# A change to a kernel

A Trainium2 kernel in Tile. Each change is traced through the code before it is run; then its result is given, and at the end why.

## The inputs

From the reference program:

~~~python
kernel_name = 'mk_flamingo_gated_d4_seqx_r4_c39a11'
~~~

The reference program's inputs, by name, type and shape:

~~~text
x: float32 [2, 1024, 256]
ctx_1024: float32 [2, 77, 256]
g_xattn: float32 [4]
g_ffn: float32 [4]
L0_ffn_w_gate: float32 [704, 256]
L0_ffn_w_up: float32 [704, 256]
L0_ffn_w_down: float32 [256, 704]
L1_xattn_Wq: float32 [256, 256]
L1_xattn_bq: float32 [256]
L1_xattn_Wk: float32 [256, 256]
L1_xattn_bk: float32 [256]
L1_xattn_Wv: float32 [256, 256]
L1_xattn_bv: float32 [256]
L1_xattn_We: float32 [256, 256]
L1_xattn_be: float32 [256]
L1_ffn_W1: float32 [256, 1024]
L1_ffn_b1: float32 [1024]
L1_ffn_W2: float32 [1024, 256]
L1_ffn_b2: float32 [256]
L2_xattn_ln_gamma: float32 [256]
L2_xattn_ln_beta: float32 [256]
L2_xattn_w_q: float32 [256, 1024]
L2_xattn_w_kv: float32 [256, 2048]
L2_xattn_w_out: float32 [1024, 256]
L2_xattn_b_out: float32 [256]
L2_xattn_gate: float32 [1]
L2_ffn_kernel: float32 [256, 256]
L2_ffn_bias: float32 [256]
L2_ffn_a: float32 [256, 16]
L2_ffn_b: float32 [16, 256]
L3_xattn_Wq: float32 [256, 256]
L3_xattn_bq: float32 [256]
L3_xattn_Wk: float32 [256, 256]
L3_xattn_bk: float32 [256]
L3_xattn_Wv: float32 [256, 256]
L3_xattn_bv: float32 [256]
L3_xattn_Wo: float32 [256, 256]
L3_xattn_bo: float32 [256]
L3_ffn_gate_w: float32 [16, 256]
L3_ffn_w_gate: float32 [16, 256, 128]
L3_ffn_w_up: float32 [16, 256, 128]
L3_ffn_w_down: float32 [16, 128, 256]
L3_ffn_sw_gate: float32 [256, 128]
L3_ffn_sw_up: float32 [256, 128]
L3_ffn_sw_down: float32 [128, 256]
~~~

## The kernel

This version passes the check below. Parts that the changes do not touch are left out, as marked.

~~~python
import heapq
import math
from collections import deque
from contextlib import ExitStack
import numpy as np
import concourse.bacc as bacc
import concourse.bass as bass
import concourse.tile as tile
from concourse import mybir
from concourse.bass_utils import run_bass_kernel_spmd
F32 = mybir.dt.float32
F16 = mybir.dt.float16
# ... lines 13 to 16 left out
PSUM = bass.MemoryType.PSUM
DRAM = bass.MemoryType.DRAM
P = 128
D = 256
S = 77
NU = 8
NT = 2
CH = NT * P
NB = 2
NHEAD = 16
NK = NHEAD * S
NC = 10
NE = 17
SX = 16.0
SC = 64.0
SW = 16.0
SQ = 64.0
SP = 4096.0
SV = 64.0
SO = 64.0
# ... lines 37 to 45 stand in the diff
PE_T = [8, 4, 0, 0, 0, 0, 0, 0]
PE_P = 8
QW = "pp"
QPE = {1: 0, 3: 0}
# ... lines 50 to 56 stand in the diff
    lo, hi = j * P, min((j + 1) * P, NK)
    return hi - lo, lo // S, (hi - 1) // S - lo // S + 1
class Buf:
    def __init__(self, raw):
        self.raw = raw
    def v(self, *dims, dt=F32):
        n = int(np.prod(dims))
        r = self.raw[:, :n * 2].bitcast(F32) if dt == F32 else self.raw[:, :n]
        names = "abcde"[:len(dims)]
        if len(dims) == 1:
            return r
# ... lines 68 to 75 stand in the diff
    def __init__(self):
        self.nc = bacc.Bacc("TRN2", target_bir_lowering=False, num_devices=1)
        self.ops = []
        self.places = {}
        self.bufs = []
        self.seen = {}
        self.tasks = []
        self.roots = {}
        self.gates = {}
    def task(self, label, *needs):
        at = {t[1]: i for i, t in enumerate(self.tasks)}
        self.tasks.append((len(self.tasks), label, [at[n] for n in needs if n in at]))
# ... lines 88 to 95 left out
        cols, dt = BUFFERS[cls][0], F32 if cls == "ps" else F16
# ... lines 97 to 100 left out
    def region(self, x):
# ... lines 102 to 109 left out
        if on_chip:
# ... lines 111 to 113 left out
            hi = lo + sum(s * (c - 1) for s, c in dims[1:]) + 1
            return name, buf, (x.offset // row, x.offset // row + n, lo * size, hi * size)
        return name, buf, (0, 1, x.offset * size, (x.offset + sum(s * (c - 1) for s, c in dims) + 1) * size)
    def note(self, engine, name, a, k):
        aps = [x for x in list(a) + list(k.values()) if hasattr(x, "tensor")]
        outs, ins = aps[:1], aps[1:]
        if "accum_out" in k:
# ... lines 121 to 130 stand in the diff
            for r in rs:
                if r is None:
                    continue
                p0, p1, lo, hi = r[2]
# ... lines 135 to 138 left out
        for rs, w in ((ins, False), (outs, True)):
# ... lines 140 to 164 left out
        elif label in GATE:
            op.pred[self.gates[GATE[label]]] = 0.0
        roots.append(i)
    def solve(self):
        ops = self.ops
# ... lines 170 to 172 left out
        key = [bias(self.tasks[op.task][1]) - r for op, r in zip(ops, rest)]
        best = None
        self.ends = []
        for _ in range(ROUNDS):
# ... lines 177 to 184 stand in the diff
        ops = self.ops
        begin = [0.0] * len(ops)
        at = [op.t + op.lat for op in ops]
        left = [len(op.succ) for op in ops]
        ready = {e: [] for e in ENGINES}
        idle = dict.fromkeys(ENGINES, 0.0)
        events = [(op.lat, i) for i, op in enumerate(ops) if not op.succ]
# ... lines 192 to 209 left out
    def forward(self, key):
        ops = self.ops
        n = len(ops)
        left = [len(op.pred) for op in ops]
        at = [0.0] * n
# ... lines 215 to 224 left out
        for i, op in enumerate(ops):
# ... lines 226 to 234 left out
            for b in op.bufs:
                c, task = self.bufs[b]
                if last[b] == i and c not in shared:
                    live[task, c].discard(b)
        turn = {c: deque(q) for c, q in turn.items()}
# ... lines 240 to 255 stand in the diff
            have = {d: len(f) for d, f in free.items()}
            have[c] -= 1
            held[task][c] += 1
            ended = set()
            def ends(t):
                if t in ended or not todo[t]:
                    return True
                if not all(ends(u) for u in self.tasks[t][2]):
                    return False
                if any(claim[t][d] - held[t][d] > have[d] for d in claim[t]):
                    return False
                for d, h in held[t].items():
                    have[d] += h
                ended.add(t)
                return True
            open_ = {t for t in range(len(self.tasks)) if any(held[t].values())}
            while open_:
                now = {t for t in open_ if ends(t)}
                if not now:
                    break
                open_ -= now
            held[task][c] -= 1
# ... lines 278 to 302 stand in the diff
                    heapq.heappush(ready[ops[i].engine], key[i])
                elif kind == 1:
                    again = False
                    for b in ops[i].bufs:
# ... lines 307 to 314 left out
                    if again:
                        for j in stuck:
                            heapq.heappush(ready[ops[j].engine], key[j])
                        stuck = []
            for e in ENGINES:
                while ready[e] and idle[e] <= now:
# ... lines 321 to 327 stand in the diff
                        c, task = self.bufs[b]
# ... lines 329 to 335 stand in the diff
                        stuck = []
                    start[i] = now
# ... lines 338 to 352 stand in the diff
                    for j in op.succ:
                        left[j] -= 1
                        at[j] = max(at[j], now + ops[j].pred[i] + (late if e == "tensor" or ops[j].pred[i] > op.t else 0.0))
                        if not left[j]:
                            heapq.heappush(events, (at[j], 0, j))
        if done < n:
            raise AssertionError(f"stuck: {({c: len(f) for c, f in free.items()}, most, sorted({(self.tasks[ops[i].task][1], self.bufs[b][0]) for i in stuck for b in ops[i].bufs if b not in place}))}")
        return end, place, start
def cost(engine, name, outs, ins, k, psum):
    size = lambda x: int(np.prod(x.shape[1:]))
# ... lines 363 to 371 stand in the diff
        fast = name in ("tensor_scalar", "tensor_copy") and not psum
        half = 0.5 if fast and all(x.dtype == F16 for x in outs + ins if size(x) > 1) else 1.0
        return 69.0 + 60.0 * per_row + n * (6.25 if name == "reciprocal" else 0.52 * half if fast else 1.04), 127.0, 0.0
    if engine == "scalar":
        return (52.0 if psum else 94.0) + 93.0 * (per_row + ("accum_out" in k)) + n * 0.833, 150.0, 0.0
    if engine == "gpsimd":
        if name == "memset":
            return 35.0 + n * 0.83, 90.0, 0.0
        if name == "tensor_tensor":
            each = 1.665 if any(len(x.ap) > 1 and list(x.ap)[-1][0] == 0 for x in ins) else 1.88 if any(x.dtype == F16 for x in ins) else 2.1
            return (630.0 if ALU.pow in k.values() or n <= 2 else 149.0 + n * each), 75.0, 0.0
# ... lines 383 to 392 stand in the diff
        self.build, self.name = build, name
# ... lines 394 to 397 left out
class Builder:
    def __init__(self, ins, plan, pools=None, tc=None, out=None):
        self.ins = ins
        self.out = out
        self.plan = plan
        self.tc = tc
        self.real = tc.nc if tc else None
        self.pools = pools
        self.nc = self
        self.calls = []
        self.made = 0
        self.drams = 0
        for e in ENGINES:
            setattr(self, e, Engine(self, e))
        if pools:
            const, psum, _ = pools
            self.raw = {}
            for cls, (cols, m) in BUFFERS.items():
                pool, dt = (psum, F32) if cls == "ps" else (const, F16)
                self.raw[cls] = [Buf(pool.tile([P, cols], dt, name=f"w_{cls}{i}")) for i in range(m)]
# ... lines 418 to 429 left out
    def tile(self, shape, dt, name):
        return self.pools[0].tile(shape, dt, name=name) if self.pools else self.plan.tensor(shape, dt, True)
    def dram(self, shape, dt, name):
        self.drams += 1
        return self.pools[2].tile(shape, dt, name=f"{name}_{self.drams}") if self.pools else self.plan.tensor(shape, dt, False)
    def get(self, cls):
        if not self.pools:
            return self.plan.buf(cls)
        self.made += 1
        return self.raw[cls][self.plan.place[self.made - 1]]
    def small(self, *dims):
        return self.get("s" if int(np.prod(dims)) <= 16 else "q").v(*dims)
    def mm(self, o, l, r, start, stop):
        self.nc.tensor.matmul(o, l, r, start=start, stop=stop, skip_group_check=True)
# ... lines 444 to 448 left out
    def split(self, src, hi, lo, scale=1.0, eng="v"):
        if scale != 1.0 and eng == "p":
            self.nc.scalar.activation(src, src, AF.Copy, scale=float(scale))
            scale = 1.0
        self.nc.scalar.activation(hi, src, AF.Copy, scale=float(scale))
        if scale != 1.0:
            self.nc.vector.scalar_tensor_tensor(lo, src, float(scale), hi, ALU.mult, ALU.subtract)
        else:
            self.eng(eng).tensor_tensor(lo, src, hi, ALU.subtract)
    def split_ps(self, ps, hi, lo, quarter=False):
        r = ps.shape[0]
        take = self.minus4I if quarter else self.minusI
        copy = lambda o: self.nc.scalar.activation(o, ps, AF.Copy, scale=0.25 if quarter else 1.0)
        copy(hi)
        self.mm(ps, take[:r, :r], hi, False, True)
        copy(lo)
# ... lines 465 to 467 left out
    def eng(self, e):
        return self.nc.gpsimd if e == "p" else self.nc.vector
    def pool_mult(self, o, a, b):
        self.nc.gpsimd.tensor_tensor(o, a, b, ALU.mult)
# ... lines 472 to 476 left out
    def setup(self):
# ... lines 478 to 481 left out
        for c, n in ((0, 1), (1, 3), (4, 4)):
# ... lines 483 to 485 left out
            if c == 0:
                self.ctxT = self.tile([P, 2, NB, S], F32, name="ctxT")
                nc.sync.dma_start(self.ctxT, self.ins["ctxT"].rearrange("(k p) (b s) -> p k b s", p=P, b=NB))
                cb = self.get("m")
                cn = cb.v(NB, D)
# ... lines 491 to 497 stand in the diff
        self.minusI = self.tile([P, P], F16, name="minusI")
        nc.scalar.activation(self.minusI, self.ident, AF.Copy, scale=-1.0)
        self.minus4I = self.tile([P, P], F16, name="minus4I")
        nc.scalar.activation(self.minus4I, self.ident, AF.Copy, scale=-4.0)
# ... lines 502 to 513 left out
    def scaled_gate(self, i, scale, j=None):
# ... lines 515 to 520 left out
    def load(self, src, *dims):
        n = int(np.prod(dims))
        b = self.get("m" if n <= 512 else "h")
# ... lines 524 to 540 stand in the diff
        h = self.get("m")
        t, hi = b.v(n)[p], h.v(n, dt=F16)[p]
        nc.sync.dma_start(t, self.ins[name].partition_broadcast(2))
        nc.vector.tensor_scalar(t, t, float(scale), None, ALU.mult)
        nc.scalar.copy(hi, t)
        nc.vector.scalar_tensor_tensor(dst, hi, self.masks[p, 2 + 3 * NC:3 + 3 * NC], t, ALU.mult, ALU.add)
    def bias_tile(self, name, n, scale):
# ... lines 548 to 554 stand in the diff
        for t in range(NT):
            nc.vector.bn_stats(st[:, t, :], src[:, t, :])
            nc.vector.bn_aggr(mv[:, t, :], st[:, t, :])
        rs = self.small(NT)
        a, b = (1.0 + EPS, EPS * EPS) if twice else (1.0, EPS)
        self.eng(SMALL).tensor_scalar(rs, mv[:, :, 1], a / (SX * SX), b / (SX * SX), ALU.mult, ALU.add)
# ... lines 561 to 567 stand in the diff
            nm = self.small(NT)
# ... lines 569 to 575 stand in the diff
            ps = self.get("ps").raw
            self.pe_T(ps, [src[:, t, k, :] for k in range(2) for t in range(NT)])
            hi, lo = (xT[:, q].rearrange("p k n -> p (k n)") for q in range(2))
            self.split_ps(ps, hi, lo)
        else:
            xhl = self.get("m").v(2, 2, NT, P, dt=F16)
# ... lines 582 to 594 stand in the diff
    def l0_attn_prep(self):
        self.g0 = self.scaled_gate(0, 1.0 / SC)
    def l0_attn(self, c):
        nc = self.nc
        b = c // 4
        xh, xl = self.normT(0, c)
# ... lines 601 to 607 left out
        eb = self.get("m")
        pe = eb.v(NT, S)
        su = self.small(NT)
# ... lines 611 to 635 left out
        rs = self.small(44)[:, :nb]
# ... lines 637 to 640 left out
        nc.scalar.activation(e, v, AF.Abs, scale=2.0 ** 22)
# ... lines 642 to 658 left out
    def quant_one(self, v, nb, scale, e, gain=1.0, eng="p"):
# ... lines 660 to 673 left out
        src = self.ins["l0_gu"].rearrange("(i p) d -> p i d", p=P)
# ... lines 675 to 685 left out
        src = self.ins["l0_down"].rearrange("(i p) d -> p i d", p=P)
# ... lines 687 to 699 left out
        sb = self.get("m")
        xs = sb.v(NT, D)
# ... lines 702 to 749 left out
    def ha_prep(self, L, gate, region):
        n = f"l{L}_"
        w = {"ks": {}, "v": {}, "v0": {}}
        rb = self.get(region)
        w["region"], w["at"] = rb, 0
        def take(cols):
            w["at"] += cols
            return rb.raw[:, w["at"] - cols:w["at"]]
        def wsplit(name, biased=False):
            sb, st = self.wload(name)
# ... lines 760 to 766 stand in the diff
        setattr(self, f"ha{L}", w)
        w["wq"] = wsplit(n + "wq", True)
        w["we"] = wsplit(n + "we")
        w["be"] = self.bias_tile(n + "be", D, SO * SW)
        w["g"] = self.scaled_gate(gate, 1.0 / (SO * SW))
        bk = self.tile([P, 2], F32, name=f"bk{L}")
# ... lines 773 to 775 left out
    def ha_prep_b(self, L, b):
# ... lines 777 to 780 left out
        wb, wk = self.wload(n + "wk")
        pb = self.get("ps")
        ps = pb.raw
        db = self.get("m")
        kt = db.v(2, S)
        for f in range(2):
            pv = ps[:, f * S:(f + 1) * S]
            for k in range(2):
                self.mm(pv, wk[:, k, f * P:(f + 1) * P], self.ctxT[:, k, b, :], k == 0, k == 1)
            nc.scalar.activation(kt[:, f, :], pv, AF.Identity, bias=w["bk"][:, f:f + 1], scale=SQ)
        khl = self.get("m").v(2, 2, S, dt=F16)
        self.split(kt, khl[:, 0], khl[:, 1])
# ... lines 793 to 800 stand in the diff
        w["ks"][b] = ks
        wb, wv = self.wload(n + "wv")
        bv = self.get("m").v(D)[:S]
        nc.sync.dma_start(bv, self.ins[n + "bv"].partition_broadcast(S))
        ps = self.get("ps").raw[:S, :D]
# ... lines 806 to 828 left out
    def softmax_part(self, sc, nh, scale, shift=0.0, by_head=False, sums=None):
# ... lines 830 to 833 left out
        eb = self.get("m")
# ... lines 835 to 843 left out
        nc.scalar.activation(pe, pe, AF.Exp, scale=scale)
# ... lines 845 to 849 left out
        phl = b.v(2, NC * P, dt=F16)
# ... lines 851 to 858 left out
    def ha(self, L, c):
# ... lines 860 to 862 left out
        xh, xl = self.normT(2 * L, c, True)
        qd = self.dram([2, D, CH], F16, "qd")
        pb = self.get("ps")
        ps = pb.raw
# ... lines 867 to 871 left out
        qhl = qb.v(2, 2, CH, dt=F16)
        hi, lo = (qhl[:, q].rearrange("p f n -> p (f n)") for q in range(2))
        if QPE[L]:
# ... lines 875 to 886 stand in the diff
            tt = slice(t * P, (t + 1) * P)
            hb, phl = self.probs_tile(0.0)
            for i, (j0, nj) in enumerate(((0, 3), (3, 3), (6, 2))):
                pb = self.get("ps")
                sc = pb.raw
                for j in range(j0, j0 + nj):
                    o = sc[:, (j - j0) * 2 * S:(j - j0 + 1) * 2 * S]
# ... lines 894 to 900 stand in the diff
            v = w["v"]
            for j in range(NC):
                r, h0, nh = chunk_heads(j)
                oc = o[:, 17 * h0:17 * (h0 + nh)]
# ... lines 905 to 914 left out
            eb = self.get("m")
# ... lines 916 to 922 stand in the diff
        ps = self.get("ps").raw
# ... lines 924 to 928 left out
    def l1_ffn_prep(self):
        self.g3 = self.scaled_gate(5, 1.0 / (SX * SW * SW))
        self.r3 = self.get("R3")
        r3 = self.r3.raw
# ... lines 933 to 949 stand in the diff
        hb = self.get("b")
        lb = self.get("b")
        hh, hl = hb.v(8, CH, dt=F16), lb.v(8, CH, dt=F16)
        for f in range(0, 8, 2):
            pb = self.get("ps")
# ... lines 955 to 962 left out
        ps = self.get("ps").raw
# ... lines 964 to 969 left out
    def l2_attn_prep(self):
        nc = self.nc
        self.g4 = self.scaled_gate(2, 1.0 / (SP * SC), 8)
        self.aff = (self.tile([P, D], F32, name="gamma"), self.tile([P, D], F32, name="beta"))
# ... lines 974 to 1058 stand in the diff
            for i, (h0, nh) in enumerate(((0, 6), (6, 6), (12, 4))):
                pb = self.get("ps")
                sc = pb.raw[:, :nh * S]
                self.mm3(sc, [((xh[:, k, tt], xl[:, k, tt]), (A[0][:, k, h0:h0 + nh, :], A[1][:, k, h0:h0 + nh, :])) for k in range(2)])
                su = self.small(6)[:, :nh]
                scale = 0.125 / (SX * SW)
                eb, pe = self.softmax_part(sc, nh, scale, 0.0, BY_HEAD[2][i], su)
# ... lines 1066 to 1074 stand in the diff
            rows = lambda j: min(P, NK + 1 - j * P)
            self.mm3(o[:, :D], [((ph[:rows(j), j, :], pl[:rows(j), j, :]), (Bm[0][:rows(j), j, :], Bm[1][:rows(j), j, :])) for j in range(NC)])
            self.residual(c, o[:, :D], self.g4, t)
    def l2_ffn_prep(self):
        nc = self.nc
        kb, kv = self.load(self.ins["l2_kernel"].rearrange("(k p) n -> p k n", p=P), 2, D)
        st = kb.v(2 * D)
        mx = self.small(1)
        nc.vector.tensor_reduce(mx, st, AX.X, ALU.max, apply_absolute_value=True)
# ... lines 1084 to 1086 left out
        rs = self.small(1)
# ... lines 1088 to 1096 left out
        sb, sa = self.load(self.ins["l2_a"].rearrange("(k p) r -> p k r", p=P), 2, 16)
# ... lines 1098 to 1101 left out
        sb = bb.v(D)[:96]
# ... lines 1103 to 1111 left out
        xh, xl = self.normT(5, c)
        pb = self.get("ps")
        ps = pb.raw
# ... lines 1115 to 1124 left out
        ps = self.get("ps").raw
# ... lines 1126 to 1131 left out
    def moe_prep(self):
# ... lines 1133 to 1142 left out
        pb = self.get("ps")
        pt = pb.raw
        for k in range(2):
# ... lines 1146 to 1152 stand in the diff
                raw = rb.raw[:, i * 1536:(i + 1) * 1536]
                hi, lo = raw[:, :768], raw[:, 768:]
                gb, _ = self.load(self.ins["l3_gu"][e].rearrange("(k p) n -> p k n", p=P), 2, D)
                self.split(gb.v(512), hi[:, :512], lo[:, :512], SW, WLO["m"])
# ... lines 1157 to 1163 left out
    def moe(self, c):
        nc = self.nc
        sb = self.get("m")
        xs = sb.v(NT, D)
        self.norm(7, self.x[c], xs)
        ss = self.small(NT)
        qb = self.get("m")
# ... lines 1171 to 1177 stand in the diff
            tt = slice(t * P, (t + 1) * P)
            self.mm3(ps[:, 16 * t:16 * t + 16], [((xh[:, k, tt], xl[:, k, tt]), (self.rw[0][:, k, :], self.rw[1][:, k, :])) for k in range(2)])
        lg = self.small(NT, 16)
        nc.vector.tensor_tensor(lg, ps[:, :NT * 16].rearrange("p (t e) -> p t e", t=NT), ss.unsqueeze(2).to_broadcast([P, NT, 16]), ALU.mult)
        nc.scalar.activation(lg, lg, AF.Exp, scale=-1.0 / SW)
# ... lines 1183 to 1189 left out
        su = self.small(NT)
# ... lines 1191 to 1194 left out
        pb = self.get("ps")
# ... lines 1196 to 1205 left out
        for e0 in range(0, NE, 2):
# ... lines 1207 to 1225 left out
            else:
                nc.vector.scalar_tensor_tensor(s, s, 1.0, banks[0][1], ALU.add, ALU.mult)
# ... lines 1228 to 1234 stand in the diff
                    tt = slice(i * CH + t * P, i * CH + (t + 1) * P)
                    self.mm3(acc[:, t * D:(t + 1) * D], [((hhl[:, 0, tt], hhl[:, 1, tt]), (dh, dl))], start=(e0 + i == 0 and t == 0), stop=(e0 + i == NE - 1))
        self.residual(c, acc, self.g7)
        nc.sync.dma_start(self.ov[c], self.x[c])
KEEP_ORDER = True
# ... lines 1240 to 1246 stand in the diff
    return 1e3 * (BIAS[int(label[1])] if label[0] == "u" else PREP.get(label, 0))
def program(k, start=0, stop=8):
# ... lines 1249 to 1261 left out
        late = [p for p in preps[s] if p[0] == "a2b1"]
# ... lines 1263 to 1276 left out
def build(tc, ins, out, stop=8, start=0):
    plan = Plan()
    like = {n: plan.nc.dram_tensor(n, list(a.shape), a.dtype, kind="ExternalInput").ap() for n, a in ins.items()}
    program(Builder(like, plan, out=plan.nc.dram_tensor("out", list(out.shape), F32, kind="ExternalOutput").ap()), start, stop)
    plan.solve()
    with ExitStack() as ctx:
        const = ctx.enter_context(tc.tile_pool(name="const", bufs=1))
        psum = ctx.enter_context(tc.tile_pool(name="psum", bufs=1, space=PSUM))
        dram = ctx.enter_context(tc.tile_pool(name="dram", bufs=1, space=DRAM))
        k = Builder(ins, plan, (const, psum, dram), tc, out)
# ... lines 1287 to 1302 stand in the diff
    a = consts()
    a["x"] = c(i["x"].reshape(2048, D))
    a["ctx"] = c(i["ctx_1024"])
    a["ctxT"] = c(i["ctx_1024"].reshape(NB * S, D).T)
# ... lines 1307 to 1324 stand in the diff
    a["l2_gamma"], a["l2_beta"] = c(i["L2_xattn_ln_gamma"]), c(i["L2_xattn_ln_beta"])
    a["l2_bout"] = c(i["L2_xattn_b_out"])
    a["l2_wqT"] = c(i["L2_xattn_w_q"].T)
# ... lines 1328 to 1336 left out
def kernel(**inputs):
    nc = bacc.Bacc("TRN2", target_bir_lowering=False, num_devices=1)
    arrays = {f"in_{k}_dram": v for k, v in layout(inputs).items()}
    ins = {k[3:-5]: nc.dram_tensor(k, v.shape, mybir.dt.from_np(v.dtype), kind="ExternalInput").ap() for k, v in arrays.items()}
# ... lines 1341 to 1345 left out
~~~

## The check

Each version is built for the chip and then run in the instruction-level simulator with its race detector on. The run must end, and the outputs must be finite and agree with the reference within bounds. A version can fail by a data race, a semaphore race, a deadlock, NaN or inf, wrong values, a read of memory that it has not written, or a refusal by the build. The simulator fills memory that was never written with NaN and refuses most reads of bytes that still belong to an earlier tile. Tile gives a tile its slot at its first write; tiles of one tag take their slots in the order in which the code first writes them, while other ready work may be reordered; a deadlock over slots is found when the kernel is built.

## Change 1, to the kernel above

~~~diff
--- before.py
+++ after.py
@@ -37,9 +37,11 @@
 SH = 8.0
 EPS = 1e-5
 BUFFERS = {"m": (1024, 23), "h": (1408, 3), "b": (2560, 7), "s": (32, 32), "q": (88, 14), "ps": (512, 8),
-           "R1": (8704, 1), "R2": (7096, 1), "R3": (9216, 1), "R4": (10048, 1), "R5": (7096, 1)}
-PLO = "vpp"
-MLO = "p"
+           "R1": (8704, 1), "R2": (7096, 1), "R3": (8192, 1), "R4": (10048, 1), "R5": (7096, 1)}
+PLO = {1: "vpp", 2: "ppp", 3: "vpp"}
+PNORM = "ppp"
+OLO = {1: "pp", 3: "pp"}
+MLO = "ppppppppp"
 WLO = {"h": "p", "f": "p", "m": "p"}
 SILU = ("vpv", "vpv")
 QMUL = "ppp"
@@ -50,7 +52,8 @@
 VLO = "v"
 VMUL = "vv"
 SMALL = "v"
-XLO = "pp"
+XLO = ["pp"] * 8
+AFFINE = "vvvvvvvv"
 NORM = "aaavvvvv"
 BY_HEAD = {1: (1, 1, 1), 2: (1, 1, 1), 3: (0, 0, 0)}
 def chunk_heads(j):
@@ -68,8 +71,8 @@
         pat = f"p ({' '.join(names)}) -> p {' '.join(names)}"
         return r.rearrange(pat, **dict(zip(names[:-1], dims[:-1])))
 class Op:
-    def __init__(self, engine, t, lat, dma, bufs):
-        self.engine, self.t, self.lat, self.dma, self.bufs = engine, t, lat, dma, bufs
+    def __init__(self, engine, t, lat, load, bufs):
+        self.engine, self.t, self.lat, self.load, self.bufs = engine, t, lat, load, bufs
         self.pred = {}
         self.succ = []
 class Plan:
@@ -121,10 +124,10 @@
             ins = [x for x in ins if x is not k["accum_out"]]
             outs = outs + [k["accum_out"]]
         psum = [self.places.get(x.tensor.name, (0, None))[1] for x in aps]
-        t, lat, dma = cost(engine, name, outs, ins, k, any(b is not None and self.bufs[b][0] == "ps" for b in psum))
+        t, lat, load = cost(engine, name, outs, ins, k, any(b is not None and self.bufs[b][0] == "ps" for b in psum))
         outs = [self.region(x) for x in outs]
         ins = [self.region(x) for x in ins]
-        op = Op(engine, t, lat, dma, {r[1] for r in outs + ins if r and r[1] is not None})
+        op = Op(engine, t, lat, load, {r[1] for r in outs + ins if r and r[1] is not None})
         op.task = len(self.tasks) - 1
         i = len(self.ops)
         for rs, w in ((ins, False), (outs, True)):
@@ -177,8 +180,11 @@
             plan = self.forward([(k, i) for i, k in enumerate(key)])
             self.ends.append(plan[0])
             if best is None or plan[0] < best[0]:
-                best = plan
+                best, best_key = plan, key
             key = self.backward(plan[2])
+        if SHIFT:
+            best = self.forward([(k + 100.0 * SHIFT[op.task], i) for i, (k, op) in enumerate(zip(best_key, ops))])
+            self.ends.append(best[0])
         self.end, self.place, self.start = best
         self.order = sorted(range(len(ops)), key=lambda i: (self.start[i], i))
     def backward(self, start):
@@ -240,16 +246,11 @@
         most = {c: max(t[c] for t in claim) for c in BUFFERS}
         free = {c: deque(range(m)) for c, (_, m) in BUFFERS.items()}
         held = [dict.fromkeys(BUFFERS, 0) for _ in self.tasks]
-        asked = {c: {} for c in BUFFERS}
-        def allowed(b, i):
+        def allowed(b):
             c, task = self.bufs[b]
-            asked[c].pop(i, None)
             if turn[c if c in shared else (c, task)][0] != b:
                 return False
             if not free[c]:
-                asked[c][i] = key[i]
-                return False
-            if strict and RESERVE and sum(k < key[i] for k in asked[c].values()) >= len(free[c]):
                 return False
             if c in shared or len(free[c]) > most[c]:
                 return True
@@ -278,25 +279,18 @@
             return not open_
         place = {}
         stuck = []
-        strict = True
         ready = {e: [] for e in ENGINES}
         idle = {e: 0.0 for e in ENGINES}
         dma_idle = 0.0
-        warm = 3600.0
+        tick, columns, warm = 0, 0.0, False
         start = [None] * n
         events = [(0.0, 0, i) for i in range(n) if not left[i]]
         heapq.heapify(events)
         now = 0.0
         end = 0.0
         done = 0
-        while events or strict and stuck:
-            strict = bool(events)
-            if strict:
-                now = events[0][0]
-            else:
-                for j in stuck:
-                    heapq.heappush(ready[ops[j].engine], key[j])
-                stuck = []
+        while events:
+            now = events[0][0]
             while events and events[0][0] <= now:
                 _, kind, i = heapq.heappop(events)
                 if kind == 0:
@@ -321,7 +315,7 @@
                     i = heapq.heappop(ready[e])[1]
                     op = ops[i]
                     want = [b for b in op.bufs if b not in place]
-                    if not all(allowed(b, i) for b in want):
+                    if not all(allowed(b) for b in want):
                         stuck.append(i)
                         continue
                     for b in want:
@@ -329,7 +323,6 @@
                         place[b] = free[c].popleft()
                         turn[c if c in shared else (c, task)].popleft()
                         held[task][c] += 1
-                        asked[c].pop(i, None)
                     if want and stuck:
                         for j in stuck:
                             heapq.heappush(ready[ops[j].engine], key[j])
@@ -338,15 +331,17 @@
                     done += 1
                     t = op.t
                     if e == "tensor":
-                        if now > idle[e] + 3400.0:
-                            warm = now + 3600.0
-                        if now < warm:
+                        if int(now / TICK) > tick:
+                            warm = int(now / TICK) == tick + 1 and columns >= 3060.0
+                            tick, columns = int(now / TICK), 0.0
+                        columns += op.load
+                        if not warm:
                             t *= 2.0
                     idle[e] = now + t
                     late = t - op.t
-                    if op.dma:
+                    if e == "sync":
                         late = max(0.0, dma_idle - now - 1100.0)
-                        dma_idle = now + 1100.0 + late + op.dma
+                        dma_idle = now + 1100.0 + late + op.load
                     heapq.heappush(events, (idle[e], 2, i))
                     heapq.heappush(events, (now + op.t + op.lat + late, 1, i))
                     end = max(end, now + op.t + op.lat + late)
@@ -363,9 +358,12 @@
     n = size(outs[0])
     per_row = sum(size(x) == 1 and i > 0 for i, x in enumerate(ins))
     if engine == "tensor":
+        rows = ins[0].shape[0] / P
         if k.get("is_transpose") or name == "transpose":
-            return 2.0 + n * 0.835, 196.0, 0.0
-        return 2.0 + (max(220.0, n * 1.67) if ins[0].dtype == F32 else max(24.0, n * 0.417)), 196.0, 0.0
+            return 2.0 + n * 0.835, 196.0, 2 * n * rows
+        if ins[0].dtype == F32:
+            return 2.0 + max(220.0, n * 1.67), 196.0, 3 * n * rows
+        return 2.0 + max(24.0, n * 0.417), 196.0, n * rows
     if engine == "vector":
         if name in ("tensor_reduce", "bn_stats"):
             n = size(ins[0])
@@ -383,10 +381,11 @@
         return 155.0 + n * (4.0 if n < 100 else 3.3), 75.0, 0.0
     moved = int(np.prod(outs[0].shape)) * (4 if outs[0].dtype == F32 else 2)
     if k.get("transpose"):
-        return max(1175.0, 348.0 + moved / 128 * 0.4375), 1860.0, 0.0
+        return max(1175.0, 348.0 + moved / 128 * 0.4375), 1860.0, moved / 128 * 0.4375
     row = min(outs[0].shape[-1], ins[0].shape[-1]) * (4 if outs[0].dtype == F32 else 2)
     dma = moved / (360.0 if row >= 512 else 180.0)
-    return 475.0, 1530.0 + dma, dma
+    return 650.0 if len(outs[0].shape) > 3 else 475.0, 1530.0 + dma, dma
+TICK = 10240.0 / 3.0
 ENGINES = ("sync", "tensor", "vector", "scalar", "gpsimd")
 class Engine:
     def __init__(self, build, name):
@@ -491,7 +490,7 @@
                 nc.sync.dma_start(cn[:S], self.ins["ctx"].rearrange("b s d -> s b d"))
                 self.ident = self.tile([P, P], F32, name="ident")
                 nc.sync.dma_start(self.ident, self.ins["c_ident"])
-                self.masks = self.tile([P, 3 + 3 * NC], F32, name="masks")
+                self.masks = self.tile([P, 4 + 3 * NC], F32, name="masks")
                 nc.sync.dma_start(self.masks, self.ins["c_masks"])
                 gv = self.tile([P, 9], F32, name="gv")
                 nc.sync.dma_start(gv, self.ins["gates"].partition_broadcast(P))
@@ -524,17 +523,14 @@
         t = b.v(*dims)[:src.shape[0]]
         self.nc.sync.dma_start(t, src)
         return b, t
-    def with_bias(self, st, name, cols, first):
-        nc = self.nc
-        r = self.get("m").v(*st.shape[1:])
-        row = self.ins[name + "0"][cols]
-        blocks = [r[:, k] for k in range(st.shape[1])] if len(st.shape) == 3 else [r]
-        for b in blocks:
-            nc.sync.dma_start(b, row.partition_broadcast(P))
-        if first:
-            nc.sync.dma_start(blocks[0][0:1], self.ins["c_zero"][:row.shape[0]].partition_broadcast(1))
-        nc.scalar.activation(r, r, AF.Copy, scale=SW)
-        nc.vector.scalar_tensor_tensor(st, st, SW, r, ALU.mult, ALU.subtract)
+    def first_row(self, name, cols):
+        r = self.get("m").v(cols.stop - cols.start)
+        self.nc.sync.dma_start(r, self.ins[name + "0"][cols].partition_broadcast(P))
+        return r
+    def with_bias(self, st, k, row):
+        r = self.get("m").v(st.shape[1])
+        self.nc.scalar.activation(r, row, AF.Identity, scale=self.masks[:, 3 + 3 * NC:] if k == 0 else SW)
+        self.nc.vector.scalar_tensor_tensor(st, st, SW, r, ALU.mult, ALU.subtract)
     def bias_rows(self, dst, name, n, scale, p=slice(0, 2)):
         nc = self.nc
         b = self.get("m")
@@ -548,7 +544,7 @@
         r = self.tile([2, n], F16, name=f"br_{name}")
         self.bias_rows(r, name, n, scale)
         return r
-    def norm(self, s, src, dst, twice=False, first=0):
+    def norm(self, s, src, dst, twice=False, first=0, affine=False):
         nc = self.nc
         st = self.small(NT, 6)
         mv = self.small(NT, 2)
@@ -561,7 +557,11 @@
         nc.gpsimd.tensor_tensor(rs, rs, self.mhalf, ALU.pow)
         if first:
             nc.gpsimd.memset(dst[:, :, 0], SX)
-        if NORM[s] == "v":
+        if affine:
+            for t in range(NT):
+                nc.vector.scalar_tensor_tensor(dst[:, t, :], src[:, t, :], mv[:, t, 0:1], self.aff[0], ALU.subtract, ALU.mult)
+                nc.vector.scalar_tensor_tensor(dst[:, t, :], dst[:, t, :], rs[:, t:t + 1], self.aff[1], ALU.mult, ALU.add)
+        elif NORM[s] == "v":
             for t in range(NT):
                 nc.vector.tensor_scalar(dst[:, t, first:], src[:, t, first:], mv[:, t, 0:1], rs[:, t:t + 1], ALU.subtract, ALU.mult)
         else:
@@ -569,7 +569,7 @@
             nc.vector.scalar_tensor_tensor(nm, mv[:, :, 0], -1.0, rs, ALU.mult, ALU.mult)
             for t in range(NT):
                 nc.scalar.activation(dst[:, t, first:], src[:, t, first:], AF.Identity, bias=nm[:, t:t + 1], scale=rs[:, t:t + 1])
-    def to_T(self, xs, pe):
+    def to_T(self, s, xs, pe):
         src = xs.rearrange("p t (k d) -> p t k d", k=2)
         xT = self.get("m").v(2, 2, CH, dt=F16)
         if pe:
@@ -582,13 +582,13 @@
             v = lambda q: xhl[:, q].rearrange("p k t d -> p t k d")
             self.nc.scalar.copy(v(0), src)
             for t in range(NT):
-                self.eng(XLO[t]).tensor_tensor(v(1)[:, t], src[:, t], v(0)[:, t], ALU.subtract)
+                self.eng(XLO[s][t]).tensor_tensor(v(1)[:, t], src[:, t], v(0)[:, t], ALU.subtract)
             self.dma_T(xT.rearrange("p q k (t d) -> p (q k t) d", d=P), xhl.rearrange("p q k t d -> p (q k t d)"))
         return xT[:, 0], xT[:, 1]
     def normT(self, s, c, one=False):
         xs = self.get("m").v(NT, D)
         self.norm(s, self.x[c], xs, first=int(one))
-        return self.to_T(xs, c < PE_T[s])
+        return self.to_T(s, xs, c < PE_T[s])
     def residual(self, c, ps, scal, t=None):
         xt = self.x[c].rearrange("p t d -> p (t d)") if t is None else self.x[c][:, t, :]
         self.nc.vector.scalar_tensor_tensor(xt, ps, scal, xt, ALU.mult, ALU.add)
@@ -760,7 +760,9 @@
             hi = take(512).rearrange("p (k n) -> p k n", k=2)
             lo = take(512).rearrange("p (k n) -> p k n", k=2)
             if biased:
-                self.with_bias(st, name, slice(0, D), True)
+                row = self.first_row(name, slice(0, D))
+                for k in range(2):
+                    self.with_bias(st[:, k], k, row)
             self.split(st, hi, lo, 1.0 if biased else SW, WLO["h"])
             return hi, lo
         w["take"] = take
@@ -793,8 +795,8 @@
         kd = self.dram([2, D, S], F16, "kd")
         nc.sync.dma_start(kd.rearrange("q (f p) s -> p (q f) s", p=P), khl.rearrange("p q f s -> p (q f) s"))
         kf = self.get("m").v(8, S, dt=F16)
-        for r in range(4):
-            nc.sync.dma_start(kf[32 * r:32 * r + 32], kd[r % 2].rearrange("(j i) s -> i j s", i=32))
+        for q in range(2):
+            nc.sync.dma_start(kf[64 * q:64 * q + 64], kd[q].rearrange("(i j) s -> i j s", i=32).unsqueeze(0).to_broadcast([2, 32, 8, S]))
         ks = take(8 * 2 * S).rearrange("p (j a s) -> p j a s", j=8, a=2)
         for a in range(2):
             nc.vector.tensor_scalar(ks[:, :, a, :], kf, self.masks[:, a:a + 1], None, ALU.mult)
@@ -875,12 +877,10 @@
             self.split_ps(ps, hi, lo, True)
         else:
             self.split(ps, hi, lo, SQ / (SX * SW))
-        for q in range(2):
-            nc.sync.dma_start(qd[q].rearrange("(f p) t -> p f t", p=P), qhl[:, q])
+        nc.sync.dma_start(qd.rearrange("q (f p) t -> p (q f) t", p=P), qhl.rearrange("p q f t -> p (q f) t"))
         sb = self.get("b")
         qs = sb.v(8, CH, dt=F16)
-        for r in range(4):
-            nc.sync.dma_start(qs[32 * r:32 * r + 32, :, :], qd[r // 2].rearrange("(j i) t -> i j t", i=32))
+        nc.sync.dma_start(qs.rearrange("p j t -> p (j t)"), qd.rearrange("q (i j) t -> (q i) (j t)", i=32).unsqueeze(0).to_broadcast([2, 64, 8 * CH]))
         fb = self.get("m")
         ohl = fb.v(2, NT, 2, P, dt=F16)
         for t in range(NT):
@@ -894,7 +894,7 @@
                     self.mm(o, qs[:, j, tt], w["ks"][b][:, j, :, :], True, True)
                 eb, pe = self.softmax_part(sc[:, :nj * 2 * S], 2 * nj, 0.25 / (SQ * SQ), math.log(SP), BY_HEAD[L][i])
                 cc = slice(j0 * 2 * S, (j0 + nj) * 2 * S)
-                self.split(pe, phl[:, 0, cc], phl[:, 1, cc], 1.0, PLO[i])
+                self.split(pe, phl[:, 0, cc], phl[:, 1, cc], 1.0, PLO[L][i])
             tb, ph, pl = self.probs_T(hb)
             ob = self.get("ps")
             o = ob.raw
@@ -916,7 +916,7 @@
             of = eb.v(16, 16)
             nc.vector.tensor_tensor(of, ov[:, :, 0:16], rd.unsqueeze(2).to_broadcast([P, 16, 16]), ALU.mult)
             fl = lambda q: ohl[:, q, t].rearrange("p k n -> p (k n)")
-            self.split(eb.v(256), fl(0), fl(1), 1.0, "p")
+            self.split(eb.v(256), fl(0), fl(1), 1.0, OLO[L][t])
         tb = self.get("m")
         oT = tb.v(8, P, dt=F16)
         self.dma_T(oT, fb.v(8 * P, dt=F16))
@@ -933,17 +933,17 @@
         v = lambda x, k: (x[:, 0:2048].rearrange("p (k n) -> p k n", k=k), x[:, 2048:4096].rearrange("p (k n) -> p k n", k=k))
         self.w1, self.w2 = v(r3[:, :4096], 2), v(r3[:, 4096:8192], 8)
         self.b2 = self.bias_tile("l1_b2", D, SX * SW * SW)
-        for name, kt, (hi, lo) in (("l1_w1", 2, self.w1), ("l1_w2", 8, self.w2)):
-            n = 2048 // kt
-            src = self.ins[name].rearrange("(k p) n -> p k n", p=P)
-            m = min(n, 512)
-            for k in range(kt):
-                for c in range(0, n, m):
-                    sb, st = self.load(src[:, k, c:c + m], m)
-                    biased = name == "l1_w1"
-                    if biased:
-                        self.with_bias(st, name, slice(c, c + m), k == 0)
-                    self.split(st, hi[:, k, c:c + m], lo[:, k, c:c + m], 1.0 if biased else SW, WLO["f"])
+        src = self.ins["l1_w1"].rearrange("(k p) n -> p k n", p=P)
+        for c in (slice(0, 512), slice(512, 1024)):
+            row = self.first_row("l1_w1", c)
+            for k in range(2):
+                sb, st = self.load(src[:, k, c], 512)
+                self.with_bias(st, k, row)
+                self.split(st, self.w1[0][:, k, c], self.w1[1][:, k, c], 1.0, WLO["f"])
+        src = self.ins["l1_w2"].rearrange("(k p) n -> p k n", p=P)
+        for k in range(0, 8, 2):
+            sb, st = self.load(src[:, k:k + 2], 2, D)
+            self.split(st, self.w2[0][:, k:k + 2], self.w2[1][:, k:k + 2], SW, WLO["f"])
     def l1_ffn(self, c):
         nc = self.nc
         xh, xl = self.normT(3, c, True)
@@ -974,85 +974,71 @@
         nc.sync.dma_start(self.aff[0], self.ins["l2_gamma"].partition_broadcast(P))
         nc.sync.dma_start(self.aff[1], self.ins["l2_beta"].partition_broadcast(P))
         nc.gpsimd.tensor_scalar(self.aff[1], self.aff[1], SX, None, ALU.mult)
-        self.AD = [self.dram([P, 2, 2, NHEAD, S], F16, f"AD{b}") for b in range(NB)]
-        self.BD = [self.dram([2, NK + 1, D], F16, f"BD{b}") for b in range(NB)]
+        self.AD = self.dram([P, NB, 2, 2, NHEAD, S], F16, "AD")
+        self.BD = [self.dram([NK + 1, 2, D], F16, f"BD{b}") for b in range(NB)]
         self.AB = {}
-        bt = self.tile([2, D], F16, name="bout")
+        bt = self.get("m").v(D, dt=F16)[:2]
         self.bias_rows(bt, "l2_bout", D, SC)
         for b in range(NB):
-            nc.sync.dma_start(self.BD[b][:, NK, :], bt)
+            nc.sync.dma_start(self.BD[b][NK], bt)
         ctxT = self.ctxT.rearrange("p k b s -> p k (b s)")
         wkv = self.ins["l2_wkv"].rearrange("(k p) n -> p k n", p=P)
-        for j0, nj in ((0, 3), (3, 3), (6, 2)):
-            kb = self.get("m")
-            kt = kb.v(nj, NB, S)
-            pb = self.get("ps")
-            ps = pb.raw[:, :nj * NB * S]
-            for j in range(nj):
-                wb, wk = self.load(wkv[:, :, (j0 + j) * P:(j0 + j + 1) * P], 2, P)
+        def keys(off, scale):
+            wb, w = self.load(wkv[:, :, off:off + 2 * P], 2, 2 * P)
+            kt = self.get("m").v(2, NB, S)
+            ps = self.get("ps").raw[:, :2 * NB * S]
+            for j in range(2):
                 for k in range(2):
-                    self.mm(ps[:, j * NB * S:(j + 1) * NB * S], wk[:, k, :], ctxT[:, k, :], k == 0, k == 1)
-            nc.scalar.activation(kb.v(nj * NB * S), ps, AF.Copy, scale=SW)
-            wqs = []
-            for j in range(nj):
-                wqs.append(self.load(self.ins["l2_wqT"][(j0 + j) * P:(j0 + j + 1) * P, :], D))
+                    self.mm(ps[:, j * NB * S:(j + 1) * NB * S], w[:, k, j * P:(j + 1) * P], ctxT[:, k, :], k == 0, k == 1)
+            nc.scalar.activation(kt.rearrange("p j b s -> p (j b s)"), ps, AF.Copy, scale=scale)
+            return kt
+        for j0 in range(0, 8, 2):
+            kt = keys(j0 * P, SW)
+            wb, wq = self.load(self.ins["l2_wqT"][j0 * P:(j0 + 2) * P].rearrange("(j p) d -> p j d", p=P), 2, D)
             for k in range(2):
+                o = self.get("h").v(NB, 2, 2, 2, S, dt=F16)
                 for a in range(2):
                     r = slice(64 * a, 64 * a + 64)
-                    pb = self.get("ps")
-                    ps = pb.raw[:, :nj * NB * S]
-                    pv = ps.rearrange("p (b j s) -> p b j s", b=NB, j=nj)
-                    for j in range(nj):
-                        self.mm(pv[:, :, j, :], wqs[j][1][r, k * P:(k + 1) * P], kt[r, j], j == 0, True)
-                    ob = self.get("m")
-                    o = ob.v(2, NB * nj * S, dt=F16)
-                    self.split_ps(ps, o[:, 0, :], o[:, 1, :])
-                    for b in range(NB):
-                        nc.sync.dma_start(self.AD[b][:, :, k, a * 8 + j0:a * 8 + j0 + nj, :], o.rearrange("p q (b j s) -> p q b j s", b=NB, s=S)[:, :, b])
+                    ps = self.get("ps").raw[:, :2 * NB * S].rearrange("p (b j s) -> p b j s", b=NB, j=2)
+                    for j in range(2):
+                        self.mm(ps[:, :, j, :], wq[r, j, k * P:(k + 1) * P], kt[r, j], j == 0, True)
+                    self.split_ps(ps, o[:, :, 0, :, a], o[:, :, 1, :, a])
+                nc.sync.dma_start(self.AD[:, :, :, k, 2 * j0:2 * j0 + 4, :].rearrange("p b q h s -> p (b q) (h s)"), o.rearrange("p b q j a s -> p (b q) (j a s)"))
         for j0 in range(0, 8, 2):
-            kb = self.get("m")
-            kt = kb.v(2, NB, S)
-            pb = self.get("ps")
-            ps = pb.raw[:, :2 * NB * S]
+            kt = keys(1024 + j0 * P, SC)
+            wb, wo = self.load(self.ins["l2_wout"][j0 * P:(j0 + 2) * P, :].rearrange("(j p) d -> p j d", p=P), 2, D)
             for j in range(2):
-                wb, wv = self.load(wkv[:, :, 1024 + (j0 + j) * P:1024 + (j0 + j + 1) * P], 2, P)
-                for k in range(2):
-                    self.mm(ps[:, j * NB * S:(j + 1) * NB * S], wv[:, k, :], ctxT[:, k, :], k == 0, k == 1)
-            nc.scalar.activation(kb.v(2 * NB * S), ps, AF.Copy, scale=SC)
-            wb, wo = self.load(self.ins["l2_wout"][j0 * P:(j0 + 2) * P, :].rearrange("(j p) d -> p j d", p=P), 2, D)
-            for b in range(NB):
-                for a in range(2):
-                    r = slice(64 * a, 64 * a + 64)
-                    pb = self.get("ps")
-                    ps = pb.raw[:S]
-                    for j in range(2):
-                        self.mm(ps[:, j * D:(j + 1) * D], kt[r, j, b, :], wo[r, j, :], j == 0, True)
-                    ob = self.get("m")
-                    o = ob.v(2, 2 * D, dt=F16)[:S]
-                    self.split_ps(ps, o[:, 0, :], o[:, 1, :])
-                    h = a * 8 + j0
-                    for q in range(2):
-                        nc.sync.dma_start(self.BD[b][q, h * S:(h + 2) * S, :].rearrange("(j s) d -> s j d", s=S), o[:, q, :].rearrange("s (j d) -> s j d", j=2))
+                for b in range(NB):
+                    ps = self.get("ps").raw[:S].rearrange("p (a d) -> p a d", a=2)
+                    for a in range(2):
+                        r = slice(64 * a, 64 * a + 64)
+                        self.mm(ps[:, a, :], kt[r, j, b, :], wo[r, j, :], a == 0, True)
+                    o = self.get("m").v(2, 2, D, dt=F16)[:S]
+                    self.split_ps(ps, o[:, :, 0], o[:, :, 1])
+                    h = 2 * (j0 + j)
+                    nc.sync.dma_start(self.BD[b][h * S:(h + 2) * S].rearrange("(a s) q d -> s a (q d)", s=S), o.rearrange("p a q d -> p a (q d)"))
     def l2_attn_prep_b(self, b):
         nc = self.nc
         rb = self.get("R4")
         A = [rb.raw[:, q * 2464:(q + 1) * 2464].rearrange("p (k h s) -> p k h s", k=2, s=S) for q in range(2)]
-        Bm = [rb.raw[:, 4928 + q * 2560:4928 + (q + 1) * 2560].rearrange("p (j n) -> p j n", j=NC) for q in range(2)]
-        self.AB[b] = (rb, A, Bm)
-        nc.sync.dma_start(rb.raw[:, :4928], self.AD[b].rearrange("p q k h s -> p (q k h s)"))
-        for q in range(2):
-            nc.sync.dma_start(Bm[q][:, :NC - 1, :], self.BD[b][q, :(NC - 1) * P, :].rearrange("(j p) n -> p j n", p=P))
-            nc.sync.dma_start(Bm[q][:NK + 1 - (NC - 1) * P, NC - 1, :], self.BD[b][q, (NC - 1) * P:, :])
+        Bm = rb.raw[:, 4928:].rearrange("p (j q n) -> p j q n", j=NC, q=2)
+        self.AB[b] = (rb, A, [Bm[:, :, q] for q in range(2)])
+        nc.sync.dma_start(rb.raw[:, :4928], self.AD[:, b].rearrange("p q k h s -> p (q k h s)"))
+        Bf = Bm.rearrange("p j q n -> p j (q n)")
+        nc.sync.dma_start(Bf[:, :NC - 1], self.BD[b][:(NC - 1) * P].rearrange("(j p) q n -> p j (q n)", p=P))
+        nc.sync.dma_start(Bf[:NK + 1 - (NC - 1) * P, NC - 1], self.BD[b][(NC - 1) * P:].rearrange("p q n -> p (q n)"))
     def l2_attn(self, c):
         nc = self.nc
         b = c // 4
         _, A, Bm = self.AB[b]
         sb = self.get("m")
         xs = sb.v(NT, D)
-        self.norm(4, self.x[c], xs, twice=True)
-        for op, v in ((ALU.mult, self.aff[0]), (ALU.add, self.aff[1])):
-            nc.gpsimd.tensor_tensor(xs, xs, v.unsqueeze(1).to_broadcast([P, NT, D]), op)
-        xh, xl = self.to_T(xs, c < PE_T[4])
+        affine = AFFINE[c] == "v"
+        self.norm(4, self.x[c], xs, twice=True, affine=affine)
+        if not affine:
+            for op, v in ((ALU.mult, self.aff[0]), (ALU.add, self.aff[1])):
+                nc.gpsimd.tensor_tensor(xs, xs, v.unsqueeze(1).to_broadcast([P, NT, D]), op)
+        xh, xl = self.to_T(4, xs, c < PE_T[4])
         for t in range(NT):
             tt = slice(t * P, (t + 1) * P)
             hb, phl = self.probs_tile(SP)
@@ -1066,9 +1052,9 @@
                 pv = eb.v(nh, S)
                 self.eng(SMALL).tensor_scalar(su, su, 1.0 / SP, None, ALU.mult)
                 nc.vector.reciprocal(su, su)
-                self.pool_mult(pv, pv, su.unsqueeze(2).to_broadcast([P, nh, S]))
+                self.eng(PNORM[i]).tensor_tensor(pv, pv, su.unsqueeze(2).to_broadcast([P, nh, S]), ALU.mult)
                 cc = slice(h0 * S, (h0 + nh) * S)
-                self.split(pe, phl[:, 0, cc], phl[:, 1, cc], 1.0, "p")
+                self.split(pe, phl[:, 0, cc], phl[:, 1, cc], 1.0, PLO[2][i])
             tb, ph, pl = self.probs_T(hb)
             ob = self.get("ps")
             o = ob.raw
@@ -1146,7 +1132,7 @@
             self.transpose(pt[:, 16 * k:16 * k + 16], gw[:, k * P:(k + 1) * P])
         self.split(pt[:, :32].rearrange("p (k n) -> p k n", k=2), self.rw[0], self.rw[1], SW)
         self.ew = []
-        for cls, n in (("R1", 5), ("R2", 4), ("R3", 6), ("R4", 2)):
+        for cls, n in (("R1", 5), ("R2", 4), ("R3", 5), ("R4", 3)):
             rb = self.get(cls)
             for i in range(n):
                 e = len(self.ew)
@@ -1171,7 +1157,7 @@
         for t in range(NT):
             nc.scalar.activation(qb.v(NT, D)[:, t, :], xs[:, t, :], AF.Square, accum_out=ss[:, t:t + 1])
         self.l2n(ss, self.mhalf, SX)
-        xh, xl = self.to_T(xs, c < PE_T[7])
+        xh, xl = self.to_T(7, xs, c < PE_T[7])
         pb = self.get("ps")
         ps = pb.raw
         for t in range(NT):
@@ -1228,7 +1214,7 @@
             nc.vector.scalar_tensor_tensor(s, banks[1][1], 0.5 * s1 * s1 * SH, s, ALU.mult, ALU.mult)
             hb = self.get("m")
             hhl = hb.v(2, 2 * CH, dt=F16)
-            self.split(s, hhl[:, 0, :n], hhl[:, 1, :n], 1.0, MLO)
+            self.split(s, hhl[:, 0, :n], hhl[:, 1, :n], 1.0, MLO[e0 // 2])
             for i in range(ne):
                 (_, dh), (_, dl) = self.ew[e0 + i]
                 for t in range(NT):
@@ -1240,7 +1226,7 @@
 AHEAD = {"f0": 9, "h1": 6, "h3": 6, "f1": 6}
 GATE = {"h1": (0, 0), "h1b0": (0, 0), "h1b1": (0, 4), "f1": (1, 0), "a2": (0, 2), "f2": (1, 4), "h3": (1, 4), "h3b0": (2, 0), "h3b1": (2, 4)}
 ROUNDS = 6
-RESERVE = False
+SHIFT = []
 BIAS = [i * 12 for i in range(8)]
 PREP = {"f0": 0}
 def bias(label):
@@ -1287,16 +1273,17 @@
         program(k, start, stop)
         k.finish()
 def consts():
-    masks = np.zeros((P, 3 + 3 * NC), np.float32)
+    masks = np.zeros((P, 4 + 3 * NC), np.float32)
     p = np.arange(P)
     for a in range(2):
         masks[:, a] = ((p % 32) // 16 == a)
     masks[:, 2 + 3 * NC] = -(p % 32 == 1).astype(np.float32)
+    masks[:, 3 + 3 * NC] = SW * (p > 0)
     for j in range(NC):
         r, h0, nh = chunk_heads(j)
         for h in range(nh):
             masks[:r, 2 + 3 * j + h] = ((j * P + p[:r]) // S == h0 + h)
-    return {"c_ident": np.eye(P, dtype=np.float32), "c_masks": masks, "c_zero": np.zeros(512, np.float32)}
+    return {"c_ident": np.eye(P, dtype=np.float32), "c_masks": masks}
 def layout(i):
     c = np.ascontiguousarray
     i = {k: np.asarray(v) for k, v in i.items()}
@@ -1307,18 +1294,21 @@
     a["gates"] = c(np.concatenate([i["g_xattn"], i["g_ffn"], i["L2_xattn_gate"]]))
     a["l0_gu"] = c(np.stack([i["L0_ffn_w_gate"].reshape(11, 64, D), i["L0_ffn_w_up"].reshape(11, 64, D)], axis=1).reshape(1408, D))
     a["l0_down"] = c(i["L0_ffn_w_down"])
+    pairs = np.arange(D).reshape(8, 32).T.reshape(-1)
     for L, T, o in ((1, False, "e"), (3, True, "o")):
         n = f"L{L}_xattn_"
         for w, k in (("q", "q"), ("k", "k"), ("v", "v"), (o, "e")):
             m = i[n + "W" + w]
             m = m.T if T else m
             if k == "q":
-                a[f"l{L}_wq0"] = c(m[0])
+                a[f"l{L}_wq0"] = c(m[0, pairs])
                 m = np.concatenate([i[n + "bq"][None], m[1:]])
+            if k in "qk":
+                m = m[:, pairs]
             a[f"l{L}_w{k}"] = c(m)
         a[f"l{L}_be"] = c(i[n + "b" + o])
         a[f"l{L}_bv"] = c(i[n + "bv"])
-        a[f"l{L}_bk"] = c(i[n + "bk"])
+        a[f"l{L}_bk"] = c(i[n + "bk"][pairs])
     a["l1_w1"] = c(np.concatenate([i["L1_ffn_b1"][None], i["L1_ffn_W1"][1:]]))
     a["l1_w10"] = c(i["L1_ffn_W1"][0])
     a["l1_w2"], a["l1_b2"] = (c(i["L1_ffn_" + q]) for q in ("W2", "b2"))
~~~

### Trace

1. Hunks in order.
- Constants: `R3` 9216 to 8192 columns; `PLO`, `MLO`, `XLO` become tables; new `PNORM`, `OLO`, `AFFINE`.
- `Op`, `note`, `solve`, `forward`, `cost`: planner only (`dma` renamed `load`, `asked` and `strict` removed, `SHIFT`, `TICK`).
- `masks` gains column 33.
- `with_bias` rewritten, `first_row` added, `c_zero` dropped.
- `norm`: affine branch on VectorE; `to_T` takes `s`.
- `wsplit`: bias per `k`.
- `kf`, `qd`, `qs` DMAs merged; split engines taken from tables.
- `l1_ffn_prep`: new load loops.
- `l2_attn_prep`, `l2_attn_prep_b`: new `AD`/`BD` layouts, new PSUM grouping, `bt` in class "m".
- `l2_attn`: affine, `PNORM`.
- `moe_prep`: experts R3 5, R4 3.
- `consts`, `layout`: mask column, `pairs` permutation.

2. Planner. `RESERVE` was False and `SHIFT = []` skips the new branch, so only the modelled times and the retry go. If ops remain stuck when events run out, `done < n` raises at build; the old retry had no relaxed rule with `RESERVE` False, so it could not have freed more. The changed buffer demand can alter this, and the claim code is left out.

3. Tables. `MLO` has 9 letters; `e0 // 2` for e0 = 0, 8, 16 gives 0, 4, 8. `XLO[s]` has s at most 7, `OLO[L][t]` has t 0..1, `AFFINE[c]` c 0..7. All are in range.

4. Expert regions. 5+4+5+3 = 17 = `NE`. R3: 5×1536 = 7680 ≤ 8192; R4: 3×1536 = 4608 ≤ 10048. `r3[:, 4096:8192]` ends exactly at the new width. SBUF use shrinks.

5. `with_bias`. `masks[:, 33:]` is [128,1] fp32, `SW * (p > 0)`. For k = 0, partition 0 gets r = 0, so the bias row stays `st*SW`; every other row is `SW*(st - row)`. For k = 1 all partitions subtract. That equals the old zero-row DMA. `first_row` writes 256 or 512 fp32, at most 2048 bytes, the size of one "m" buffer. `l{L}_wq0` is permuted by `pairs` like the columns of `wq`, bias row included, since the concatenation precedes `m[:, pairs]`.

6. Affine. Old: `((x-m)*rs)*gamma + beta`. New: `(x-m)*gamma`, then `*rs + beta`. Same value; each instruction has one pointer scalar, and both SBUF inputs start at partition 0.

7. `pairs`. `arange(256).reshape(8,32).T` gives `pairs[i*8+j] = j*32+i`, so DRAM row `i*8+j` holds old feature `j*32+i`, and "(i j)" with i=32 delivers what "(j i)" delivered. `kf`: partitions 0-63 hold k hi twice, 64-127 k lo twice. `qs`: "(q i)" twice gives hi, lo, hi, lo. Quadrant products: qh·kh, ql·kh, qh·kl, ql·kl, all four terms. `masks[:, a]` still selects `(p % 32) // 16`, head 2j+a. `bk` is permuted too; its load is left out, and `kt[:, f]` uses it by the same feature index. The source is [2,64,2048] against a [128,2048] destination: equal counts, and a repeating source is legal. Whether the builder accepts the differing ranks is not printed.

8. `keys`. The load is 2×256 = 512 fp32, class "m". PSUM width 2×2×77 = 308 ≤ 512. Group j = 0 runs k = 0, 1 before j = 1 starts with `start=True`, so the cleared bits belong to a finished group.

9. `AD`. `o` is 2·2·2·2·77 = 1232 fp16 ≤ 1408 in "h". Each a takes its own `self.get("ps")`; j = 0 starts, j = 1 overwrites disjoint columns with clear bits; `split_ps` then accumulates on set bits. Head index (j a) maps to `2*j0 + 2j + a`: j0 = 0 gives 0..3, j0 = 2 gives 4..7, j0 = 6 gives 12..15, for both k. All of `AD` is written before `self.AD[:, b]`, 2·2·16·77 = 4928 elements. The `split_ps` moving operand `hi` is [128, b, j, s], three free dims, 308 columns.

10. `BD` layout. `h = 2 * (j0 + j)`: 0, 2, … 14; rows up to 16×77 = 1232, and row 1232 comes from `bt` ([2,256] to `BD[b][NK]`). The head order agrees with step 9. `Bm` is 10048 − 4928 = 5120 = 10×2×256; last chunk 1233 − 1152 = 81 rows, matching `rows(9)`.

11. `BD` matmuls. The lines:
`ps = self.get("ps").raw[:S].rearrange("p (a d) -> p a d", a=2)`
`r = slice(64 * a, 64 * a + 64)`
`self.mm(ps[:, a, :], kt[r, j, b, :], wo[r, j, :], a == 0, True)`
A "ps" buffer is [128,512] fp32, one bank. Trip a = 0: operands on partitions 0-63, output partitions 0-76, bytes 0-1023. Trip a = 1: operands on 64-127, output partitions 0-76, bytes 1024-2047 of the same bank. The accumulate bits are right: a = 1 finds its columns clear and overwrites.

12. Do the two writes come from different row tiles? The Trainium skill, "TensorE: Matmul & The Clock Gate", ties the row position to the operands' start partition and states that matmuls in distinct row groups run concurrently. Here the rows are 0 and 64. The old code took a fresh `self.get("ps")` inside `for a`, and its two matmuls into one bank shared `r`; that separation is gone in this loop, while step 9 keeps it.

13. Does anything order them? The two outputs are disjoint bytes and the inputs are only read, so no data dependency exists between them; Tile gives two TensorE instructions queue order only. Program-order start and end does not prevent overlap. The Trainium skill, "PSUM — Partial Sum Buffer", says different row tiles cannot use one bank at once, software must synchronise them, and two such writes of one tiling mode into one bank × quadrant raise a collision, even though disjoint addresses are involved. Both cover quadrants 0-2. No semaphore stands between them even if the planner slips other matmuls in. This occurs in all 4×2×2 = 16 trips, first at j0 = 0, j = 0, b = 0. The following `minusI[:77,:77]` matmul waits on the ScalarE copy of the whole bank and is not affected.

14. `l1_ffn_prep`. `w1` columns 0-511 and 512-1023 for k = 0, 1; `w2` k = 0, 2, 4, 6 in pairs of 2×256. Both halves of `r3` are fully written.

15. Weighing. Layouts, counts and values close in steps 3 to 10 and 14. Possible earlier stops are a build refusal of the broadcast DMA shapes or the planner assertion, neither shown by printed lines. The unordered pair of row tiles in one bank is present on every schedule. The forecast is a PSUM bank conflict in the `BD` loop of `l2_attn_prep`, with some room for a pass should the detector not flag that pair.

Verdict before the run: it fails with a data race (chance of passing: 27 in 100).

### Result

The version failed with a data race.

~~~text
PsumBankConflict: PSUM bank conflict (core 0): PE WRITE(w_ps3_145) and the earlier PE WRITE(w_ps3_145) both use PSUM bank 3, partitions 0-31, and nothing orders them: the earlier instruction is PE instruction #1345 and engine PE is only synchronized with PE instructions through #1328. PSUM collision: two Tensor Engine matmuls from different row tiles (stationary operands at SBUF partitions 0 and 64, tiling mode 64x128) write the same PSUM bank quadrant (partitions 0-76 and 0-76) without ordering. The PE array runs different row tiles of one tiling mode concurrently; on trn2 this is NRT error 1004 (PSUM_COLLISION) at 4 or more fp32 columns per matmul and silently wrong sums at 1-2 columns.
Prior Instruction I-2053 :  PE Matmult wait:S[DVE_49]>=471 out=[dt.float32@w_ps3_145_set:[[512, 77], [1, 256]]] in=[dt.float32@w_m11_74_set:[[512, 64], [1, 256]], dt.float32@w_m15_78_set:[[512, 64], [1, 77]]] start_tensor_calc=True stop_tensor_calc=True tile_size=(64, 128) tile_position=(0, 0) 
Current Instruction I-2055 :  PE Matmult out=[dt.float32@w_ps3_145_set+256:[[512, 77], [1, 256]]] in=[dt.float32@w_m11_74_set+32768:[[512, 64], [1, 256]], dt.float32@w_m15_78_set+32768:[[512, 64], [1, 77]]] start_tensor_calc=False stop_tensor_calc=True tile_size=(64, 128) tile_position=(64, 0)  update:S[PE_49]+=6
~~~

## Trying a fix

Steps 11 to 13 found this. Instructions I-2053 and I-2055 are trips a = 0 and a = 1, tile positions (0, 0) and (64, 0), both in w_ps3_145, bank 3. A bank must hold one value of a, with j as its two column halves.

~~~diff
--- before.py
+++ after.py
@@ -1008,14 +1008,14 @@
             kt = keys(1024 + j0 * P, SC)
             wb, wo = self.load(self.ins["l2_wout"][j0 * P:(j0 + 2) * P, :].rearrange("(j p) d -> p j d", p=P), 2, D)
-            for j in range(2):
-                for b in range(NB):
-                    ps = self.get("ps").raw[:S].rearrange("p (a d) -> p a d", a=2)
-                    for a in range(2):
-                        r = slice(64 * a, 64 * a + 64)
-                        self.mm(ps[:, a, :], kt[r, j, b, :], wo[r, j, :], a == 0, True)
+            for b in range(NB):
+                for a in range(2):
+                    r = slice(64 * a, 64 * a + 64)
+                    ps = self.get("ps").raw[:S].rearrange("p (j d) -> p j d", j=2)
+                    for j in range(2):
+                        self.mm(ps[:, j, :], kt[r, j, b, :], wo[r, j, :], j == 0, True)
                     o = self.get("m").v(2, 2, D, dt=F16)[:S]
                     self.split_ps(ps, o[:, :, 0], o[:, :, 1])
-                    h = 2 * (j0 + j)
-                    nc.sync.dma_start(self.BD[b][h * S:(h + 2) * S].rearrange("(a s) q d -> s a (q d)", s=S), o.rearrange("p a q d -> p a (q d)"))
+                    rows = self.BD[b][2 * j0 * S:(2 * j0 + 4) * S].rearrange("(j a s) q d -> s a j (q d)", a=2, s=S)
+                    nc.sync.dma_start(rows[:, a], o.rearrange("p j q d -> p j (q d)"))
     def l2_attn_prep_b(self, b):
         nc = self.nc
~~~

Each bank now takes both matmuls from one row tile, where queue order is enough; j = 1 overwrites columns whose bits j = 0 cleared. There are still 16 banks and 16 "m" outputs, of 1024 fp16 columns. The DMA sends j to head 2*(j0 + j) + a, matching AD. The strided destination gives the left-out planner code overlapping byte ranges, which should only add order. A fault later in l2_attn or the experts could still show, though steps 4 to 10 found none. Chance of passing: 85 in 100.

The patched version passed the check.

The run confirms that the patched version passes the whole check; it was not run on a chip. The patch cures the fault by grouping the matmuls by row tile, and puts no wait between the two matmuls of a bank. It gives up the adjacent head pair per `BD` store: each store now writes two heads a stride apart. Whether the interleaved stores of a = 0 and a = 1 are ordered against each other rests on left-out lines. "A bank must hold one value of a" is too strong, since a wait between the two matmuls would also serve. The `AD` loop already takes a bank per `a`, so it needs no mending.

## Why change 1 failed

The deciding rule comes from the Trainium skill, "PSUM — Partial Sum Buffer": matmuls from different row tiles of one tiling mode may not write one bank × quadrant at once without synchronisation, even at disjoint columns. Before the change `self.get("ps")` stood inside `for a`, so the matmuls sharing a bank shared `r`. By that page a chip is exposed too: error 1004 at four or more fp32 columns, here 256.

The trace in hindsight. Steps 11 to 13 decided it, and they hold but for one sentence of step 13 that goes further than the run shows. "No semaphore stands between them even if the planner slips other matmuls in" is shown only for the reported pair, whose trip (j0, j, b) the message does not name. Step 15's "is present on every schedule" goes too far in the same way: on another schedule a matmul placed between the two could carry a wait that orders them. Steps 2 and 7 rested on left-out lines (the claim code, the `bk` load, the builder's handling of broadcast ranks). The failing version built and ran, so neither the planner assertion nor a DMA refusal occurred. The patched version keeps the layouts of steps 5 to 9 and 14, and its outputs agree with the reference; that supports them together, in the simulator, and tests none alone.

To carry over. When loops around matmuls whose operands are slices of fewer than 128 partitions are reordered, list for each PSUM bank the start partitions of the operands of every matmul that writes it. Matmuls of different row tiles of one tiling mode that write the same bank and quadrant need separate banks, separate quadrants, or a wait or an explicit drain between them, even with disjoint columns.
